# A change to a kernel

A Trainium2 kernel in raw Bass. Each change is traced through the code before it is run; then its result is given, and at the end why.

## The inputs

From the reference program:

~~~python
kernel_name = 'mk_xattn_seq_d1_seqx_r4_8f152c'
~~~

The reference program's inputs, by name, type and shape:

~~~text
x: float32 [8, 512, 256]
ctx_1024: float32 [8, 512, 256]
L0_xattn_scorer_logits: float32 [1, 512]
L0_xattn_ln1_g: float32 [256]
L0_xattn_ln1_b: float32 [256]
L0_xattn_c_attn_w: float32 [256, 768]
L0_xattn_c_attn_b: float32 [768]
L0_xattn_attn_proj_w: float32 [256, 256]
L0_xattn_attn_proj_b: float32 [256]
L0_xattn_lnx_g: float32 [256]
L0_xattn_lnx_b: float32 [256]
L0_xattn_q_attn_w: float32 [256, 256]
L0_xattn_q_attn_b: float32 [256]
L0_xattn_x_kv_w: float32 [256, 512]
L0_xattn_x_kv_b: float32 [512]
L0_xattn_x_proj_w: float32 [256, 256]
L0_xattn_x_proj_b: float32 [256]
L0_xattn_ln2_g: float32 [256]
L0_xattn_ln2_b: float32 [256]
L0_xattn_fc_w: float32 [256, 1024]
L0_xattn_fc_b: float32 [1024]
L0_xattn_mlp_proj_w: float32 [1024, 256]
L0_xattn_mlp_proj_b: float32 [256]
~~~

## The kernel

This version passes the check below. Parts that the changes do not touch are left out, as marked.

~~~python
from contextlib import ExitStack
import numpy as np
# ... lines 3 to 8 stand in the diff
AX = mybir.AxisListType
P = 128
NB, T, H = 8, 512, 256
NH = 16
HD = H // NH
INNER = 4 * H
EPS = 1e-5
SCALE = HD ** -0.5
TB = T // P
HC = H // P
FC = INNER // P
GH = 4
NG = NH // GH
HP = NH // HC
# ... lines 23 to 34 stand in the diff
COLS = {}
for _name, _n in (("ln1_g", HC), ("ln1_b", HC), ("lnx_g", HC), ("lnx_b", HC), ("ln2_g", HC),
                  ("ln2_b", HC), ("q1", HC), ("k1", HC), ("q2", HC), ("k2", HC), ("fc_b", FC)):
    COLS[_name] = (sum(n for _, n in COLS.values()), _n)
NCOL = sum(n for _, n in COLS.values())
ROWS = ("v1", "proj1", "v2", "proj2", "mlp")
TILES = 3
# ... lines 42 to 56 stand in the diff
UNUSUAL = {
    ("Y", 0): """0:dq1 0:dk1 0:dR 8:v1.0 9:v1.1""",
    ("X", 1): """0:tc.0< 0:tc.1< 0:R1< 0:ta1.0< 2:ta1.1< 4:p1.0< 5:p1.1< 7:k2.0< 9:k2.1< 12:v2.0 14:v2.1
            16:tx.0< 17:tx.1< 19:q2.0< 21:q2.1< 21:dq2 21:dk2 20:L1 22:R2 27:t1.0 28:t1.1 30:q1.0
# ... lines 61 to 67 left out
            12:y.2 12:u.6 12:f.7 12:u.7""",
    ("Y", NB + 1): """0:G.3 0:y.3 0:ma.0 0:m.0 0:ma.1 0:m.1 0:ma.2 0:m.2 0:ma.3 2:m.3""",
}
OFFSET = {"L1": 1, "t1": 1, "q1": 1, "k1": 1, "v1": 1, "dq1": 1, "dk1": 1,
# ... lines 72 to 78 stand in the diff
        beat, _, names = word.partition(":")
        for name in names.split(","):
            off = -1 if name.endswith("<") else 0
            name, _, part = name.rstrip("<").partition(".")
# ... lines 83 to 88 left out
def other(name):
    return name[0] + ("2" if name[1] == "1" else "1")
class Attn:
    def __init__(self, kind, like, i):
        off = 0 if kind == "self" else -1
        self.kind, self.like, self.b = kind, like + off, i + off
        if kind == "self":
            self.n = 0 if self.like == 0 else 2 * self.b - 1
        else:
            self.n = 2 * NB - 1 if self.like == NB - 1 else 2 * self.b + 2
# ... lines 99 to 102 left out
def items(like, i):
    slots = [("Y", like - 1, i - 1), ("X", like, i), ("Y", like, i), ("X", like + 1, i + 1)]
    around = [attention_of(*s) for s in slots]
    for s, slot in ((1, "X"), (2, "Y")):
        def fixed(name, position, part=None):
            at, tile = around[s + position // BEATS], position % BEATS
            if at is not None:
                yield name, tile if part is None else part, at.like, at.b, at, tile // GT
# ... lines 111 to 120 stand in the diff
                    yield from fixed("ON", beat - GT)
                elif what == "plan":
                    for name, part, blike, b in plan[beat]:
                        yield name, part, blike, b, None, None
def is_dense(name):
    return name not in ("M", "S", "PV", "R1", "R2", "R3", "L1", "u", "G", "y", "ma", "dR", "dq1", "dk1", "dq2", "dk2")
STARTED, BEFORE, _count = {}, {}, {}
for _like in range(FIRST, END + 1):
    STARTED[_like] = dict(_count)
    BEFORE[_like] = sum(n for key, n in _count.items() if "." not in key and is_dense(key))
# ... lines 131 to 152 stand in the diff
MAX_TILES = ((3,), (2,), (1, 0))
EXP_TILES = ((0,), (1,), (2, 3))
def widths(kind):
    return [min(T, P * (q + 1) + LAST[kind]) for q in range(TB)]
def block_kernel(nc, x, ctx, logits, w_qkv, w_proj1, w_q2, w_kv2, w_proj2, w_fc, w_mlp, cols, rows, out):
    with ExitStack() as stack:
        def sb(name, shape, dt=F32):
            return stack.enter_context(nc.sbuf_tensor(name, shape, dt))
        def sem(name):
            return stack.enter_context(nc.semaphore(name))
        max_scores = stack.enter_context(nc.psum_tensor("max_scores", [P, MAX_BANKS, T], F32))
        scores = stack.enter_context(nc.psum_tensor("scores", [P, EXP_BANKS, T], F32))
        pv_out = stack.enter_context(nc.psum_tensor("pv_out", [P, T], F32))
# ... lines 166 to 170 left out
        proj2_w = sb("proj2_w", [P, HC, H])
        fc_w = sb("fc_w", [P, HC, INNER])
        mlp_w = sb("mlp_w", [P, FC, H])
# ... lines 174 to 181 stand in the diff
        hold = sb("hold", [P, TB, H])
        hidden2 = sb("hidden2", [P, TB, H])
        normed = sb("normed", [P, TB, H])
        attn_out = sb("attn_out", [P, TB, H])
        feat_a = sb("feat_a", [P, HC, T])
        feat_b = sb("feat_b", [P, HC, T])
# ... lines 188 to 206 stand in the diff
        recip = sb("recip", [P, 2, TB, GH])
        stats = sb("stats", [P, TB, 6])
        mean_var = sb("mean_var", [P, TB, 2])
# ... lines 210 to 216 left out
        consts_pool = sem("consts_pool")
        consts_dve = sem("consts_dve")
        const_rows_loaded = sem("const_rows_loaded")
        bias_rows_loaded = sem("bias_rows_loaded")
# ... lines 221 to 224 left out
        stack_loaded = {n: sem(f"{n}_stacked") for n in ("q1", "k1", "q2", "k2")}
        max_loaded = sem("max_loaded")
        dense_made = sem("dense_made")
        max_scores_made = sem("max_scores_made")
        max_scores_read = sem("max_scores_read")
        scores_made = sem("scores_made")
        exp_done = sem("exp_done")
# ... lines 232 to 246 stand in the diff
        inner_ready = sem("inner_ready")
        square_ready = sem("square_ready")
        cubic_ready = sem("cubic_ready")
        tanh_ready = sem("tanh_ready")
        gelu_ready = sem("gelu_ready")
        out_ready = sem("out_ready")
        resid_ready = {n: sem(f"{n}_added") for n in ("R1", "R2", "R3")}
        stats_ready = {n: sem(f"stats_{n}") for n in ("t1", "tx", "t2")}
        aggr_ready = {n: sem(f"aggr_{n}") for n in ("t1", "tx", "t2")}
        norm_step = {n: sem(f"norm_step_{n}") for n in ("t1", "tx", "t2")}
# ... lines 257 to 266 stand in the diff
        def gate(eng, sem_, value):
            eng.wait_ge(sem_, value)
            eng.sem_inc(gates_passed, 1)
        def iterations(eng, body, after_first=None):
            for like in range(FIRST, END):
                body(like, like)
                if like == FIRST and after_first:
                    after_first()
# ... lines 275 to 287 stand in the diff
                return sum_ready[name], b * 2 + part + 1
# ... lines 289 to 297 stand in the diff
                w = widths(kind)[TB - 1 - k]
                found.append((at, T - w, w))
                at += w
            return found
        @block.sync
        def _(sp):
            sp.dma_start(x_in[:], x[0].rearrange("(t p) h -> p t h", p=P)).then_inc(x_loaded, 16)
            sp.dma_start(col[:], cols).then_inc(params_loaded, 16)
            sp.dma_start(qkv_w[:], w_qkv.rearrange("(c p) n -> p c n", p=P)).then_inc(qkv_loaded, 16)
            sp.dma_start(row[:], rows.partition_broadcast(P)).then_inc(params_loaded, 16)
            sp.dma_start(key_bias[:], logits).then_inc(params_loaded, 16)
            for dst, src in ((proj1_w, w_proj1), (kv2_w, w_kv2), (q2_w, w_q2), (proj2_w, w_proj2),
# ... lines 310 to 325 stand in the diff
                        wait(sp, resid_ready["R2"], seen("R2"))
                        sp.dma_start(hidden1[:], x[b].rearrange("(t p) h -> p t h", p=P)).then_inc(resid_loaded, 16)
                    if name == "tc" and part == HC - 1 and blike < NB - 1:
                        wait(sp, turned["tc"], (b + 1) * HC)
                        if blike + 2 < NB:
                            sp.dma_start(x_in[:], x[b + 2].rearrange("(t p) h -> p t h", p=P)).then_inc(x_loaded, 16)
                        else:
                            sp.dma_start(x_in[:], ctx[NB - 1].rearrange("(t p) h -> p t h", p=P)).then_inc(ctx_loaded, 16)
                    if name == "t1" and part == HC - 1:
# ... lines 335 to 337 left out
                        else:
                            sp.dma_start(x_in[:], x[1].rearrange("(t p) h -> p t h", p=P)).then_inc(x_loaded, 16)
                    if name in ("dq1", "dk1", "dq2", "dk2"):
                        name = name[1:]
                        kind = "self" if name[1] == "1" else "cross"
                        dst = (q_stack if name[0] == "q" else k_stack)[kind]
                        if kind == "cross":
                            sp.wait_ge(hi[name], (b + 1) * HC)
                        if blike > 0:
# ... lines 347 to 363 stand in the diff
            iterations(sp, body, key_bias_rows)
            sp.wait_ge(out_stored, NB * TB * 16)
        @block.tensor
        def _(pe):
            pe.wait_ge(consts_pool, POOL_CONSTS)
            pe.wait_ge(qkv_loaded, 16)
            def turn(dst, src, part, ready=None, before=0):
                for t in range(TB):
                    if ready and part == 0:
                        pe.wait_ge(ready, before + t + 1)
                    last = pe.transpose(dst[:, t * P:(t + 1) * P], src[:, t, part * P:(part + 1) * P], ident[:])
                return last
            def by_feature(dst, w, at, src):
                for c in range(HC):
                    last = pe.matmul(dst, w[:, c, at:at + P], src[:, c, :], start=(c == 0), stop=(c == HC - 1))
                return last
            def by_token(dst, src, w, at, t, some=range(HC), chunks=HC):
                for c in some:
                    last = pe.matmul(dst, src[:, c, t * P:(t + 1) * P], w[:, c, at:at + H],
                                     start=(c == 0), stop=(c == chunks - 1))
                return last
            def body(like, i):
                k = 0
                recent = [x_ for x_ in items(like - 1, i - 1) if is_dense(x_[0])] if like > FIRST else []
                def claim():
                    if len(recent) >= 2:
                        wait(pe, *released(recent[-2]))
                    return (BEFORE[like] + k) % 2
# ... lines 392 to 430 stand in the diff
                        pe.wait_ge(masked, at.n * NH * 2 + (g + 1) * GH * 2 - (TB - 1 - part))
                        if part == 0:
                            if g == 0:
                                pe.wait_ge(v_ready["v1" if at.kind == "self" else "v2"], (at.b + 1) * 2)
                        c0, q0, w = prob_cols(at.kind)[part]
                        for j in range(GH):
                            head = g * GH + j
                            last = pe.matmul(pv_out[32 * j:32 * j + 32, q0:T],
# ... lines 439 to 443 left out
                    if name == "ma":
                        bank = claim()
                        pe.wait_ge(gelu_ready, b * PAIRS + PAIRS // 2)
                        by_token(dense[:, bank, 0:H], inner, mlp_w, 0, part, range(FC // 2), FC)
                    if not is_dense(name):
                        continue
                    bank = (BEFORE[like] + k) % 2 if name == "m" else claim()
                    recent.append(item)
# ... lines 452 to 459 stand in the diff
                            last = pe.transpose(d[:, t * P:(t + 1) * P], o_turn[:, t * P:(t + 1) * P], ident[:])
                    elif name in ("t1", "tx", "t2"):
                        last = turn(d, x_in if name == "t1" else normed, part, norm_ready[name], b * TB)
                    elif name == "tc":
                        pe.wait_ge(ctx_loaded, (b + 1) * 16)
                        last = turn(d, x_in, part)
                    elif name in ("ta1", "ta2"):
# ... lines 467 to 469 left out
                        last = turn(d, attn_out, part)
                    elif name in ("q1", "k1"):
                        pe.wait_ge(turned["t1"], (b + 1) * HC)
                        last = by_feature(d, qkv_w, (name == "k1") * H + part * P, feat_a)
# ... lines 474 to 492 left out
                    else:
                        pe.wait_ge(gelu_ready, (b + 1) * PAIRS)
                        last = by_token(d[:, 0:H], inner, mlp_w, 0, part, range(FC // 2, FC), FC)
# ... lines 496 to 500 left out
        def _(act):
            act.wait_ge(consts_pool, POOL_CONSTS)
            nc.scalar.activation(o_turn[:, 0:TB], minus_half[:], ACT.Exp)
            act.wait_ge(params_loaded, 3 * 16)
            def column(name, part):
# ... lines 506 to 526 stand in the diff
                    elif name in ("t1", "tx", "t2"):
                        ln = {"t1": "ln1", "tx": "lnx", "t2": "ln2"}[name]
                        act.wait_ge(dense_made, made)
# ... lines 530 to 535 left out
                    elif name in hi:
                        if part == 0:
                            for n in "12":
                                wait(act, stack_loaded[name[0] + n], seen("d" + name[0] + n) * 96)
                        act.wait_ge(dense_made, made)
                        nc.scalar.activation(parts[name[0]][:, 0, part, :], d, ACT.Identity,
                                             bias=column(name, part)).then_inc(hi[name], 1)
                    elif name == "f":
                        act.wait_ge(dense_made, made)
                        nc.scalar.activation(inner[:, part, :], d, ACT.Identity,
# ... lines 546 to 555 stand in the diff
                        act.wait_ge(cubic_ready, b * FC + 2 * part + 2)
                        nc.scalar.activation(gelu_temp[part], gelu_temp[part], ACT.Tanh,
                                             scale=GELU_CUBIC * (2 / np.pi) ** 0.5).then_inc(tanh_ready, 1)
# ... lines 559 to 561 left out
                body(like, i)
            iterations(act, counted)
        @block.vector
# ... lines 565 to 586 stand in the diff
            def bias_row(name):
                return row[:, ROWS.index(name), :]
            def statistics(name, src, b, seen):
                wait(dve, norm_step["t1"], seen("L1") * 4)
                wait(dve, norm_step["tx"], seen("p1.1") * 4)
                wait(dve, norm_step["t2"], seen("p2.1") * 4)
                for t in range(TB):
                    last = nc.vector.bn_stats(stats[:, t, :], src[:, t, :])
                last.then_inc(stats_ready[name], 1)
                gate(dve, stats_ready[name], b + 1)
                for t in range(TB):
# ... lines 598 to 604 stand in the diff
                        d = dense[:, (BEFORE[like] + k) % 2, :]
                        k += 1
                    if name == "L1":
# ... lines 608 to 636 stand in the diff
                        nc.vector.reciprocal(recip[:, g % 2], o[:, :, :, HD]).then_inc(recip_ready, 1)
                        dve.wait_ge(recip_ready, at.n * NG + g + 1)
                        dst = attn_out[:, :, g * GH * HD:(g + 1) * GH * HD]
                        nc.vector.tensor_tensor(dst.rearrange("p q (h e) -> p q h e", h=GH), o[:, :, :, 0:HD],
# ... lines 641 to 655 stand in the diff
                        for t in range(2):
                            at_ = (2 * part + t) * VROW
                            dst = v_ones[kind][:, at_:at_ + VROW].rearrange("p (h e) -> p h e", e=VW)[:, :, 0:HD]
                            last = nc.vector.tensor_tensor(
                                dst, d[:, t * H:(t + 1) * H].rearrange("p (h e) -> p h e", e=HD),
                                bias_row(name).rearrange("p (h e) -> p h e", e=HD), ALU.add)
                        last.then_inc(v_ready[name], 1)
# ... lines 663 to 682 left out
                    elif name == "u":
# ... lines 684 to 686 left out
                        nc.vector.scalar_tensor_tensor(out=v, in0=v, scalar=1 / GELU_CUBIC, in1=inner[:, part, :],
                                                       op0=ALU.add, op1=ALU.mult).then_inc(cubic_ready, 1)
                    elif name == "y":
                        dve.wait_ge(tanh_ready, b * PAIRS + part + 1)
                        v = inner[:, 2 * part:2 * part + 2, :]
                        nc.vector.scalar_tensor_tensor(out=v, in0=gelu_temp[part], scalar=1.0, in1=v,
                                                       op0=ALU.add, op1=ALU.mult).then_inc(gelu_ready, 1)
            iterations(dve, body, split_key_bias)
# ... lines 695 to 710 stand in the diff
                                               .to_broadcast([P, TB, H]), ALU.add)
            def normalise(name, dst, src, b):
                gate(pool, aggr_ready[name], b + 1)
                nc.gpsimd.tensor_scalar(var_eps[:], mean_var[:, :, 1], EPS, None, ALU.add).then_inc(norm_step[name], 1)
# ... lines 715 to 724 left out
            def body(like, i):
                for (name, part, blike, b, at, g), seen in ordered(like, i):
# ... lines 727 to 737 left out
                    elif name == "p1" and part == 1:
                        wait(pool, gelu_ready, seen("y"))
                        wait(pool, turned["t2"], seen("t2"))
                        normalise("tx", normed, hidden1, b)
                    elif name == "p2" and part == 1:
                        wait(pool, turned["tx"], seen("tx"))
                        normalise("t2", normed, hidden2, b)
# ... lines 745 to 766 stand in the diff
           L0_xattn_x_proj_b, L0_xattn_ln2_g, L0_xattn_ln2_b, L0_xattn_fc_w, L0_xattn_fc_b,
           L0_xattn_mlp_proj_w, L0_xattn_mlp_proj_b):
    import concourse.bacc as bacc
# ... lines 770 to 796 left out
    args = [nc.dram_tensor(n, a.shape, mybir.dt.from_np(a.dtype), kind="ExternalInput").ap()
            for n, a in arrays.items()]
    args.append(nc.dram_tensor("out_y", (NB, T, H), F32, kind="ExternalOutput").ap())
    block_kernel(nc, *args)
    return run_bass_kernel_spmd(nc, [arrays], core_ids=[0]).results[0]["out_y"]
~~~

## The check

Each version is built for the chip and then run in the instruction-level simulator with its race detector on. The run must end, and the outputs must be finite and agree with the reference within bounds. A version can fail by a data race, a semaphore race, a deadlock, NaN or inf, wrong values, a read of memory that it has not written, or a refusal by the build. The simulator fills memory that was never written with NaN and refuses most reads of bytes that still belong to an earlier tile.

## Change 1, to the kernel above

~~~diff
--- before.py
+++ after.py
@@ -3,6 +3,7 @@
 import concourse.bass as bass
 from concourse import mybir
 F32 = mybir.dt.float32
+F32R = mybir.dt.float32r
 BF16 = mybir.dt.bfloat16
 ACT = mybir.ActivationFunctionType
 ALU = mybir.AluOpType
@@ -23,12 +24,14 @@
 VW = HD + 1
 VROW = NH * VW
 VALL = TB * VROW + 32 - VW
-NEG = -3.0e38
-STACK = 6 * HD
+STACK = 3 * HD
 LAST = {"self": 0, "cross": 2}
-KMAX = {"self": STACK, "cross": STACK + 3}
+KMAX = {"self": STACK, "cross": STACK + 2}
 KALL = {kind: KMAX[kind] + 2 for kind in KMAX}
-PARTS = {"q": (0, 1, 0, 1, 2, 0), "k": (0, 0, 1, 1, 0, 2)}
+PARTS = {"q": (0, 1, 0), "k": (0, 0, 1)}
+HALF = P // 2
+STEP_Q = (2.0 ** 26, 2.0 ** -47)
+STEP_K = (-2.0 ** 27, -2.0 ** 100)
 PAIRS = FC // 2
 GELU_CUBIC = 0.044715
 TP = 2
@@ -42,15 +45,15 @@
 GT = GH * TILES
 BEATS = NG * GT
 LEAD = GT + 6
-PV_AT, ON_AT, MT_AFTER = (3, 5, 7, 8), 10, 2
+PV_AT, ON_AT, MT_AFTER = {4: (0, 1), 7: (2, 3)}, 10, 2
 BEAT = ("M", "S", "PV", "MT", "ON", "plan")
 MAX_BANKS, EXP_BANKS = 3, 2
 PLAN = {
-    "X": """0:dq2 0:dk2 1:L1 2:ma.3 4:m.3 8:v2.0 9:v2.1 11:t1.0 12:ta2.0 13:ta2.1 14:t1.1 15:p2.0
+    "X": """0:dq2 9:dk2 1:L1 2:ma.3 4:m.3 8:v2.0 9:v2.1 11:t1.0 12:ta2.0 13:ta2.1 14:t1.1 15:p2.0
             17:p2.1 18:R2 19:q1.0 22:q1.1 24:k1.0 26:k1.1 26:t2.0 27:t2.1 31:f.0 33:u.0 33:f.1 35:u.1
             35:f.2 36:G.0 38:y.0 38:u.2 38:f.3 39:R3 41:u.3 41:f.4 42:G.1 43:u.4 43:f.5 44:y.1 46:u.5
             46:f.6 46:G.2""",
-    "Y": """0:dq1 0:dk1 0:u.6 0:y.2 0:f.7 0:dR 2:u.7 3:G.3 5:y.3 4:R1 8:v1.0 8:v1.1 11:tc.0 12:ta1.0
+    "Y": """0:dq1 9:dk1 0:u.6 0:y.2 0:f.7 0:dR 2:u.7 3:G.3 5:y.3 4:R1 8:v1.0 8:v1.1 11:tc.0 12:ta1.0
             14:tc.1 14:ta1.1 16:p1.0 17:p1.1 20:k2.0 21:k2.1 22:ma.0 24:m.0 26:tx.0 27:tx.1 29:q2.0
             32:q2.1 35:ma.1 37:m.1 43:ma.2 45:m.2""",
 }
@@ -72,7 +75,7 @@
           "tc": 0, "k2": 0, "ta1": 0, "dR": 0, "R1": 0, "p1": 0, "tx": 0, "q2": 0,
           "v2": -1, "R2": -1, "R3": -2, "dq2": -1, "dk2": -1,
           "ta2": -2, "p2": -2, "t2": -2, "f": -2, "u": -2, "G": -2, "y": -2, "ma": -2, "m": -2}
-FIRST, LOOP_FROM, LOOP_TO, END = -1, 3, NB - 2, NB + 2
+FIRST, END = -1, NB + 2
 def planned(slot, like, i):
     beats = [[] for _ in range(BEATS)]
     for word in UNUSUAL.get((slot, like), PLAN[slot]).split():
@@ -111,10 +114,11 @@
         plan = planned(slot, like, i)
         for beat in range(BEATS):
             for what in BEAT:
-                if what in "MS":
+                if what in "MS" and beat % 2 == 0:
                     yield from fixed(what, beat + (LEAD if what == "M" else 0))
                 elif what == "PV" and beat % GT in PV_AT:
-                    yield from fixed("PV", beat - beat % GT - GT, PV_AT.index(beat % GT))
+                    for kb in PV_AT[beat % GT]:
+                        yield from fixed("PV", beat - beat % GT - GT, kb)
                 elif what == "MT" and (beat + LEAD) % GT == MT_AFTER - 1:
                     yield from fixed("MT", beat + LEAD - GT)
                 elif what == "ON" and beat % GT == ON_AT:
@@ -131,22 +135,16 @@
     for _item in items(_like, _like) if _like < END else ():
         for _key in (_item[0], f"{_item[0]}.{_item[1]}"):
             _count[_key] = _count.get(_key, 0) + 1
-PER_LOOP = BEFORE[LOOP_FROM + 1] - BEFORE[LOOP_FROM]
-assert PER_LOOP % 2 == 0
 class Seen:
-    def __init__(self, like, i):
-        self.like, self.i, self.within = like, i, {}
+    def __init__(self, like):
+        self.like, self.within = like, {}
     def after(self, name, part):
         for key in (name, f"{name}.{part}"):
             self.within[key] = self.within.get(key, 0) + 1
     def __call__(self, name):
-        n = STARTED[self.like].get(name, 0) + self.within.get(name, 0)
-        if isinstance(self.i, int):
-            return n
-        assert n > 0, name
-        return n + (self.i - LOOP_FROM) * (STARTED[LOOP_FROM + 1][name] - STARTED[LOOP_FROM][name])
+        return STARTED[self.like].get(name, 0) + self.within.get(name, 0)
 def ordered(like, i):
-    seen = Seen(like, i)
+    seen = Seen(like)
     for item in items(like, i):
         yield item, seen
         seen.after(item[0], item[1])
@@ -174,8 +172,8 @@
         col = sb("col", [P, NCOL])
         row = sb("row", [P, len(ROWS), H])
         ident = sb("ident", [P, P])
-        ident_b = sb("ident_b", [P, P], BF16)
-        mask = sb("mask", [P, T + LAST["cross"]], BF16)
+        step_q = sb("step_q", [P, P], BF16)
+        step_k = sb("step_k", [P, P + 2], BF16)
         minus_half = sb("minus_half", [P, TB])
         x_in = sb("x_in", [P, TB, H])
         hidden1 = sb("hidden1", [P, TB, H])
@@ -188,19 +186,17 @@
         inner = sb("inner", [P, FC, T])
         key_bias = inner[0:1, 0, :]
         key_rest = inner[0:1, 1:3, :]
-        key_parts = inner[0:1, 3:5, :].bitcast(BF16).rearrange("p a (b t) -> p (a b) t", t=T)
-        signs_both = inner[0:3, 5, :].bitcast(BF16)
-        signs = {"minus": signs_both[:, 0:T], "plus": signs_both[:, T:2 * T]}
-        parts = {s: sb(f"parts_{s}", [P, 3, HC, T], BF16) for s in "qk"}
-        rest = {s: sb(f"rest_{s}", [P, HC, T]) for s in "qk"}
-        gelu_temp = [normed[:].rearrange("p t h -> p (t h)").rearrange("p (c t) -> p c t", t=T), rest["q"][:], rest["k"][:]]
-        gelu_temp.append(gelu_temp[0])
-        q_stack = {k: sb(f"q_stack_{k}", [KALL[k], NH, T], BF16) for k in KALL}
-        k_stack = {k: sb(f"k_stack_{k}", [KALL[k], NH, T], BF16) for k in KALL}
+        key_parts = inner[0:1, 3:5, :]
+        signs = {"minus": inner[0:2, 5, :], "plus": inner[0:2, 6, :]}
+        parts = {s: sb(f"parts_{s}", [P, 2, HC, T], F32R) for s in "qk"}
+        gelu_more = sb("gelu_more", [P, 2, T])
+        gelu_temp = 2 * [normed[:].rearrange("p t h -> p (t h)").rearrange("p (c t) -> p c t", t=T), gelu_more[:]]
+        q_stack = {k: sb(f"q_stack_{k}", [P, NH // 2, T], F32R) for k in KALL}
+        k_stack = {k: sb(f"k_stack_{k}", [P, NH // 2, T], F32R) for k in KALL}
         v_ones = {k: sb(f"v_ones_{k}", [P, VALL]) for k in KALL}
         row_max = sb("row_max", [P, 2, GH * TB])
-        max_parts = sb("max_parts", [P, 2 * GH * TB], BF16)
-        max_rows = sb("max_rows", [2 * GH * TB, P], BF16)
+        max_hi = sb("max_hi", [GH * TB, P], F32R)
+        max_lo = sb("max_lo", [GH * TB, P], F32R)
         WMAX = sum(widths("cross"))
         probs = sb("probs", [P, 2 * GH, WMAX])
         o_turn = sb("o_turn", [P, T])
@@ -232,15 +228,12 @@
         masked = sem("masked")
         pv_done = sem("pv_done")
         o_copied = sem("o_copied")
-        max_hi = sem("max_hi")
-        max_split = sem("max_split")
-        max_rows_ready = sem("max_rows_ready")
+        max_hi_ready = sem("max_hi_ready")
+        max_lo_ready = sem("max_lo_ready")
         recip_ready = sem("recip_ready")
         attn_ready = sem("attn_ready")
         turned = {n: sem(f"{n}_turned") for n in ("t1", "tc", "tx", "t2", "ta1", "ta2")}
         hi = {n: sem(f"{n}_hi") for n in stack_loaded}
-        remains = {n: sem(f"{n}_rest") for n in stack_loaded}
-        mid = {n: sem(f"{n}_mid") for n in stack_loaded}
         lo = {n: sem(f"{n}_lo") for n in stack_loaded}
         v_ready = {n: sem(f"{n}_ready") for n in ("v1", "v2")}
         sum_ready = {n: sem(f"{n}_sum") for n in ("p1", "p2")}
@@ -257,10 +250,6 @@
         norm_ready = {n: sem(f"norm_{n}") for n in ("t1", "tx", "t2")}
         gates_passed = sem("gates_passed")
         block = stack.enter_context(nc.Block())
-        def dense_of(like, i):
-            if LOOP_FROM <= like < LOOP_TO:
-                return BEFORE[LOOP_FROM] + (i - LOOP_FROM) * PER_LOOP
-            return BEFORE[like]
         def wait(eng, sem_, value):
             if not (isinstance(value, int) and value <= 0):
                 eng.wait_ge(sem_, value)
@@ -275,13 +264,13 @@
         def released(item):
             name, part, _, b, at, g = item
             if name == "MT":
-                return max_rows_ready, at.n * NG + g + 1
+                return max_lo_ready, at.n * NG + g + 1
             if name == "ON":
                 return attn_ready, at.n * NG + g + 1
             if name in turned:
                 return turned[name], b * HC + part + 1
-            if name in remains:
-                return remains[name], b * HC + part + 1
+            if name in lo:
+                return lo[name], b * HC + part + 1
             if name in v_ready:
                 return v_ready[name], b * 2 + part + 1
             if name in sum_ready:
@@ -289,9 +278,9 @@
             if name == "f":
                 return square_ready, b * FC + part + 1
             return out_ready, b * TB + part + 1
-        def mask_of(kind, q):
-            at = T - P * (q + 1) + LAST["cross"] - LAST[kind]
-            return mask[:, at:at + widths(kind)[q]]
+        def mask_of(kind, q, half):
+            at = LAST["cross"] - LAST[kind]
+            return step_k[half * HALF:(half + 1) * HALF, at:at + widths(kind)[q] - P * q]
         def prob_cols(kind):
             at, found = 0, []
             for k in range(TB):
@@ -310,16 +299,18 @@
                              (fc_w, w_fc), (mlp_w, w_mlp)):
                 sp.dma_start(dst[:], src.rearrange("(c p) n -> p c n", p=P)).then_inc(weights_loaded, 16)
             sp.wait_ge(consts_pool, POOL_CONSTS)
-            for dst, src in ((k_stack["self"][KMAX["self"]:KALL["self"], :, :], signs["minus"][0:2, :]),
-                             (k_stack["cross"][KMAX["cross"]:KALL["cross"], :, :], signs["minus"][0:2, :]),
-                             (q_stack["cross"][STACK:KMAX["cross"], :, :], signs["plus"][:])):
-                sp.dma_start(dst, src.unsqueeze(1).to_broadcast([src.shape[0], NH, T])
-                             ).then_inc(const_rows_loaded, 16)
+            for half in (0, HALF):
+                for dst, src in ((k_stack["self"][half + KMAX["self"]:half + KALL["self"], :, :], signs["minus"]),
+                                 (k_stack["cross"][half + KMAX["cross"]:half + KALL["cross"], :, :], signs["minus"]),
+                                 (q_stack["cross"][half + STACK:half + KMAX["cross"], :, :], signs["plus"])):
+                    sp.dma_start(dst.bitcast(F32), src.unsqueeze(1).to_broadcast([2, NH // 2, T])
+                                 ).then_inc(const_rows_loaded, 16)
             def key_bias_rows():
                 sp.wait_ge(consts_dve, DVE_CONSTS)
-                for r in range(3):
-                    sp.dma_start(k_stack["cross"][STACK + r:STACK + r + 1, :, :],
-                                 key_parts[0:1, r:r + 1, :].to_broadcast([1, NH, T])).then_inc(bias_rows_loaded, 16)
+                for half in (0, HALF):
+                    for r in range(2):
+                        sp.dma_start(k_stack["cross"][half + STACK + r:half + STACK + r + 1, :, :].bitcast(F32),
+                                     key_parts[0:1, r:r + 1, :].to_broadcast([1, NH // 2, T])).then_inc(bias_rows_loaded, 16)
             def body(like, i):
                 for (name, part, blike, b, at, g), seen in ordered(like, i):
                     if name == "dR":
@@ -347,17 +338,23 @@
                             before = Attn(kind, blike - 1 + (kind == "cross"), b - 1 + (kind == "cross"))
                             wait(sp, scores_made, (before.n + 1) * BEATS)
                         src = parts[name[0]]
-                        for p_, ready in ((0, hi), (1, mid), (2, lo)):
+                        for p_, ready in ((0, hi), (1, lo)):
                             if ready is not hi or kind == "self":
                                 sp.wait_ge(ready[name], (b + 1) * HC)
                             for r, which in enumerate(PARTS[name[0]]):
-                                if which == p_:
-                                    sp.dma_start(dst[r * HD:(r + 1) * HD, :, :],
-                                                 src[:, p_].rearrange("p c t -> p (c t)")).then_inc(stack_loaded[name], 16)
+                                for c in range(HC):
+                                    if which == p_:
+                                        row0 = c * HALF + r * HD
+                                        sp.dma_start(dst[row0:row0 + HD, :, :].bitcast(F32),
+                                                     src[:, p_, c].bitcast(F32)).then_inc(stack_loaded[name], 16)
                     if name == "MT":
-                        sp.wait_ge(max_rows_ready, at.n * NG + g + 1)
-                        sp.dma_start(q_stack[at.kind][KMAX[at.kind]:KALL[at.kind], g * GH:(g + 1) * GH, :],
-                                     max_rows[:]).then_inc(max_loaded, 16)
+                        pairs, n = slice(g * GH // 2, (g + 1) * GH // 2), GH * TB // 2
+                        for r, (ready, rows_) in enumerate(((max_hi_ready, max_hi), (max_lo_ready, max_lo))):
+                            sp.wait_ge(ready, at.n * NG + g + 1)
+                            for half in range(2):
+                                row0 = half * HALF + KMAX[at.kind] + r
+                                sp.dma_start(q_stack[at.kind][row0:row0 + 1, pairs, :].bitcast(F32),
+                                             rows_[half * n:(half + 1) * n, :].bitcast(F32)).then_inc(max_loaded, 16)
                     if name == "m":
                         sp.wait_ge(out_ready, b * TB + part + 1)
                         sp.dma_start(out[b, part * P:(part + 1) * P, :], hidden2[:, part, :]).then_inc(out_stored, 16)
@@ -392,39 +389,43 @@
                 for item in items(like, i):
                     name, part, blike, b, at, g = item
                     if name == "M":
-                        head, r = part // TILES, part % TILES
+                        pair, r = part // (2 * TILES), part // 2 % TILES
                         if part == 0:
                             n = "1" if at.kind == "self" else "2"
                             pe.wait_ge(stack_loaded["q" + n], (at.b + 1) * 6 * 16)
                             pe.wait_ge(stack_loaded["k" + n], (at.b + 1) * 6 * 16)
                             if at.kind == "self" and at.like == 0:
-                                pe.wait_ge(const_rows_loaded, 3 * 16)
-                                pe.wait_ge(consts_dve, 1)
+                                pe.wait_ge(const_rows_loaded, 6 * 16)
                             if at.kind == "cross" and at.like == 0:
-                                pe.wait_ge(bias_rows_loaded, 3 * 16)
-                        rows_ = KMAX[at.kind]
+                                pe.wait_ge(bias_rows_loaded, 4 * 16)
                         W = widths(at.kind)
-                        bank = part % MAX_BANKS
-                        wait(pe, max_scores_read, at.n * BEATS + part + 1 - MAX_BANKS)
+                        wait(pe, max_scores_read, at.n * BEATS + part + 2 - MAX_BANKS)
                         c0 = 0
                         for q in MAX_TILES[r]:
-                            last = pe.matmul(max_scores[:, bank, c0:c0 + W[q]],
-                                             q_stack[at.kind][0:rows_, head, q * P:(q + 1) * P],
-                                             k_stack[at.kind][0:rows_, head, 0:W[q]], start=True, stop=True)
+                            for half in range(2):
+                                rows_ = slice(half * HALF, half * HALF + KMAX[at.kind])
+                                pe.matmul(max_scores[:, (part + half) % MAX_BANKS, c0:c0 + W[q]],
+                                          q_stack[at.kind][rows_, pair, q * P:(q + 1) * P],
+                                          k_stack[at.kind][rows_, pair, 0:W[q]], start=True, stop=False)
+                            for half in range(2):
+                                last = pe.matmul(max_scores[:, (part + half) % MAX_BANKS, c0 + q * P:c0 + W[q]],
+                                                 step_q[half * HALF:(half + 1) * HALF, :],
+                                                 mask_of(at.kind, q, half), start=False, stop=True)
                             c0 += W[q]
                         last.then_inc(max_scores_made, 1)
                     elif name == "S":
-                        head, r = part // TILES, part % TILES
+                        pair, r = part // (2 * TILES), part // 2 % TILES
                         if part % GT == 0:
-                            pe.wait_ge(max_loaded, (at.n * NG + g + 1) * 16)
-                        rows_ = KALL[at.kind]
-                        wait(pe, exp_done, at.n * BEATS + part + 1 - EXP_BANKS)
+                            pe.wait_ge(max_loaded, (at.n * NG + g + 1) * 4 * 16)
+                        wait(pe, exp_done, at.n * BEATS + part + 2 - EXP_BANKS)
                         c0 = 0
                         for kb in EXP_TILES[r]:
                             _, q0, w = prob_cols(at.kind)[kb]
-                            last = pe.matmul(scores[:, part % EXP_BANKS, c0:c0 + w],
-                                             k_stack[at.kind][0:rows_, head, kb * P:(kb + 1) * P],
-                                             q_stack[at.kind][0:rows_, head, q0:T], start=True, stop=True)
+                            for half in range(2):
+                                rows_ = slice(half * HALF, half * HALF + KALL[at.kind])
+                                last = pe.matmul(scores[:, (part + half) % EXP_BANKS, c0:c0 + w],
+                                                 k_stack[at.kind][rows_, pair, kb * P:(kb + 1) * P],
+                                                 q_stack[at.kind][rows_, pair, q0:T], start=True, stop=True)
                             c0 += w
                         last.then_inc(scores_made, 1)
                     elif name == "PV":
@@ -452,8 +453,8 @@
                     k += 1
                     d = dense[:, bank, :]
                     if name == "MT":
-                        pe.wait_ge(max_split, at.n * NG + g + 1)
-                        last = pe.transpose(d.bitcast(BF16)[0:2 * GH * TB, 0:P], max_parts[:], ident_b[:])
+                        pe.wait_ge(max_scores_read, at.n * BEATS + (g + 1) * GT)
+                        last = pe.matmul(d[0:GH * TB, 0:P], row_max[:, g % 2, :], ident[:], start=True, stop=True)
                     elif name == "ON":
                         pe.wait_ge(o_copied, at.n * NG + g + 1)
                         for t in range(TB):
@@ -506,21 +507,23 @@
                 at = COLS[name][0] + part
                 return col[:, at:at + 1]
             def body(like, i):
-                made = dense_of(like, i)
+                made = BEFORE[like]
                 for (name, part, blike, b, at, g), seen in ordered(like, i):
                     if is_dense(name):
                         made = made + 1
                         d = dense[:, (BEFORE[like] + is_first[0]) % 2, :]
                         is_first[0] += 1
                     if name == "S":
-                        head, r = part // TILES, part % TILES
+                        pair, r = part // (2 * TILES), part // 2 % TILES
                         if part % GT == 0:
                             wait(act, pv_done, at.n * NG + g - 1)
                         cols_ = prob_cols(at.kind)
                         c0, w = cols_[EXP_TILES[r][0]][0], sum(cols_[kb][2] for kb in EXP_TILES[r])
-                        act.wait_ge(scores_made, at.n * BEATS + part + 1)
-                        nc.scalar.activation(probs[:, head % (2 * GH), c0:c0 + w], scores[:, part % EXP_BANKS, 0:w],
-                                             ACT.Exp, scale=SCALE).then_inc(exp_done, 1)
+                        act.wait_ge(scores_made, (at.n * BEATS + part) // 2 + 1)
+                        for half in range(2):
+                            nc.scalar.activation(probs[:, (2 * pair + half) % (2 * GH), c0:c0 + w],
+                                                 scores[:, (part + half) % EXP_BANKS, 0:w],
+                                                 ACT.Exp, scale=SCALE).then_inc(exp_done, 1)
                     elif name == "PV" and part == TB - 1:
                         act.wait_ge(pv_done, at.n * NG + g + 1)
                         nc.scalar.copy(o_turn[:], pv_out[:]).then_inc(o_copied, 1)
@@ -546,10 +549,7 @@
                                              bias=column("fc_b", part)).then_inc(inner_ready, 1)
                         pair = part // 2
                         if part % 2 == 0:
-                            wait(act, gelu_ready, b * PAIRS + (pair == 3))
-                            if pair in (1, 2):
-                                for n in "12":
-                                    wait(act, lo["qk"[pair - 1] + n], seen("qk"[pair - 1] + n))
+                            wait(act, gelu_ready, b * PAIRS + max(pair - 1, 0))
                         nc.scalar.activation(gelu_temp[pair][:, part % 2, :], d, ACT.Square,
                                              bias=column("fc_b", part)).then_inc(square_ready, 1)
                     elif name == "G":
@@ -565,22 +565,14 @@
         def _(dve):
             for kind in KALL:
                 nc.vector.memset(v_ones[kind][:], 1.0)
-            dve.wait_ge(consts_pool, POOL_CONSTS)
-            nc.vector.tensor_copy(ident_b[:], ident[:]).then_inc(consts_dve, 1)
             def split_key_bias():
                 dve.wait_ge(params_loaded, 3 * 16)
-                steps = (
-                    lambda: nc.vector.tensor_scalar_mul(key_bias[:], key_bias[:], 1.0 / SCALE),
-                    lambda: nc.vector.tensor_copy(key_parts[:, 0, :], key_bias[:]),
-                    lambda: nc.vector.tensor_tensor(key_rest[:, 0, :], key_bias[:], key_parts[:, 0, :], ALU.subtract),
-                    lambda: nc.vector.tensor_copy(key_parts[:, 1, :], key_rest[:, 0, :]),
-                    lambda: nc.vector.tensor_tensor(key_rest[:, 1, :], key_rest[:, 0, :], key_parts[:, 1, :], ALU.subtract),
-                    lambda: nc.vector.tensor_copy(key_parts[:, 2, :], key_rest[:, 1, :]),
-                )
-                for n, step in enumerate(steps):
-                    if n:
-                        dve.wait_ge(consts_dve, n + 1)
-                    step().then_inc(consts_dve, 1)
+                nc.vector.tensor_scalar_mul(key_bias[:], key_bias[:], 1.0 / SCALE).then_inc(consts_dve, 1)
+                dve.wait_ge(consts_dve, 1)
+                nc.vector.tensor_copy(key_parts[:, 0, :].bitcast(F32R), key_bias[:]).then_inc(consts_dve, 1)
+                dve.wait_ge(consts_dve, 2)
+                nc.vector.tensor_tensor(key_parts[:, 1, :].bitcast(F32R), key_bias[:], key_parts[:, 0, :],
+                                        ALU.subtract).then_inc(consts_dve, 1)
             def column(name, part):
                 at = COLS[name][0] + part
                 return col[:, at:at + 1]
@@ -598,7 +590,7 @@
                     last = nc.vector.bn_aggr(mean_var[:, t, :], stats[:, t, :])
                 last.then_inc(aggr_ready[name], 1)
             def body(like, i):
-                made, k = dense_of(like, i), 0
+                made, k = BEFORE[like], 0
                 for (name, part, blike, b, at, g), seen in ordered(like, i):
                     if is_dense(name):
                         made = made + 1
@@ -608,29 +600,27 @@
                         dve.wait_ge(x_loaded, (b + 1) * 16)
                         statistics("t1", x_in, b, seen)
                     elif name == "M":
-                        j, r = part // TILES % GH, part % TILES
+                        j, r = part // (2 * TILES) % (GH // 2), part // 2 % TILES
                         W = widths(at.kind)
-                        dve.wait_ge(max_scores_made, at.n * BEATS + part + 1)
-                        c0 = 0
-                        for q in MAX_TILES[r]:
-                            c = j * TB + q
-                            tile = max_scores[:, part % MAX_BANKS, c0:c0 + W[q]]
-                            last = nc.vector.tensor_tensor_reduce(
-                                out=tile, in0=tile, in1=mask_of(at.kind, q), scale=1.0, scalar=NEG, op0=ALU.add, op1=ALU.max,
-                                accum_out=row_max[:, g % 2, c:c + 1])
-                            c0 += W[q]
-                        last.then_inc(max_scores_read, 1)
-                        if part % GT == GT - 1:
-                            n = GH * TB
-                            dve.wait_ge(max_scores_read, at.n * BEATS + (g + 1) * GT)
-                            nc.vector.tensor_copy(max_parts[:, 0:n], row_max[:, g % 2, :]).then_inc(max_hi, 1)
-                            dve.wait_ge(max_hi, at.n * NG + g + 1)
-                            nc.vector.tensor_tensor(max_parts[:, n:2 * n], row_max[:, g % 2, :], max_parts[:, 0:n],
-                                                    ALU.subtract).then_inc(max_split, 1)
+                        if part % GT == 0:
+                            wait(dve, max_lo_ready, at.n * NG + g - 1)
+                        dve.wait_ge(max_scores_made, (at.n * BEATS + part) // 2 + 1)
+                        for half in range(2):
+                            c0 = 0
+                            for q in MAX_TILES[r]:
+                                c = (half * GH // 2 + j) * TB + q
+                                last = nc.vector.tensor_reduce(row_max[:, g % 2, c:c + 1],
+                                                               max_scores[:, (part + half) % MAX_BANKS, c0:c0 + W[q]],
+                                                               AX.X, ALU.max)
+                                c0 += W[q]
+                            last.then_inc(max_scores_read, 1)
                     elif name == "MT":
                         dve.wait_ge(dense_made, made)
-                        wait(dve, max_loaded, (at.n * NG + g) * 16)
-                        nc.vector.tensor_copy(max_rows[:], d.bitcast(BF16)[0:2 * GH * TB, 0:P]).then_inc(max_rows_ready, 1)
+                        wait(dve, max_loaded, (at.n * NG + g) * 4 * 16)
+                        top = d[0:GH * TB, 0:P]
+                        nc.vector.tensor_copy(max_hi[:], top).then_inc(max_hi_ready, 1)
+                        dve.wait_ge(max_hi_ready, at.n * NG + g + 1)
+                        nc.vector.tensor_tensor(max_lo[:], top, max_hi[:].bitcast(F32), ALU.subtract).then_inc(max_lo_ready, 1)
                     elif name == "ON":
                         o = d.rearrange("p (q h e) -> p q h e", q=TB, h=GH)
                         dve.wait_ge(dense_made, made)
@@ -641,15 +631,11 @@
                                                 recip[:, g % 2].unsqueeze(3).to_broadcast([P, TB, GH, HD]),
                                                 ALU.mult).then_inc(attn_ready, 1)
                     elif name in hi:
-                        n = b * HC + part + 1
-                        wait(dve, lo[name], b * HC)
-                        wait(dve, lo[other(name)], seen(other(name)))
-                        dve.wait_ge(hi[name], n)
-                        nc.vector.scalar_tensor_tensor(out=rest[name[0]][:, part, :], in0=d, scalar=column(name, part),
-                                                       in1=parts[name[0]][:, 0, part, :], op0=ALU.add,
-                                                       op1=ALU.subtract).then_inc(remains[name], 1)
-                        dve.wait_ge(remains[name], n)
-                        nc.vector.tensor_copy(parts[name[0]][:, 1, part, :], rest[name[0]][:, part, :]).then_inc(mid[name], 1)
+                        dve.wait_ge(hi[name], b * HC + part + 1)
+                        both = parts[name[0]]
+                        nc.vector.scalar_tensor_tensor(out=both[:, 1, part, :], in0=d, scalar=column(name, part),
+                                                       in1=both[:, 0, part, :].bitcast(F32), op0=ALU.add,
+                                                       op1=ALU.subtract).then_inc(lo[name], 1)
                     elif name in v_ready:
                         dve.wait_ge(dense_made, made)
                         kind = "self" if name == "v1" else "cross"
@@ -695,16 +681,27 @@
         @block.gpsimd
         def _(pool):
             nc.gpsimd.memset(ident[:], 0.0).then_inc(consts_pool, 1)
-            nc.gpsimd.memset(mask[:], 0.0).then_inc(consts_pool, 1)
+            nc.gpsimd.memset(step_q[:], 0.0).then_inc(consts_pool, 1)
+            nc.gpsimd.memset(step_k[:], 0.0).then_inc(consts_pool, 1)
             nc.gpsimd.memset(minus_half[:], -0.5).then_inc(consts_pool, 1)
-            nc.gpsimd.memset(signs["minus"][:], -1.0).then_inc(consts_pool, 1)
-            nc.gpsimd.memset(signs["plus"][:], 1.0).then_inc(consts_pool, 1)
-            pool.wait_ge(consts_pool, 5)
+            nc.gpsimd.memset(signs["minus"], -1.0).then_inc(consts_pool, 1)
+            nc.gpsimd.memset(signs["plus"], 1.0).then_inc(consts_pool, 1)
+            pool.wait_ge(consts_pool, 6)
             nc.gpsimd.affine_select(out=ident[:], in_=ident[:], compare_op=ALU.not_equal, fill=1.0, base=0,
                                     pattern=[[-1, P]], channel_multiplier=1).then_inc(consts_pool, 1)
-            nc.gpsimd.affine_select(out=mask[:], in_=mask[:], compare_op=ALU.is_ge, fill=NEG,
-                                    base=T - P + LAST["cross"], pattern=[[-1, T + LAST["cross"]]],
-                                    channel_multiplier=1).then_inc(consts_pool, 1)
+            for n, (fill, base) in enumerate(((STEP_Q[0], 0), (STEP_Q[0], P), (STEP_Q[1], -1), (STEP_Q[1], P - 1))):
+                pool.wait_ge(consts_pool, 7 + n)
+                nc.gpsimd.affine_select(out=step_q[:], in_=step_q[:], compare_op=ALU.not_equal, fill=fill, base=base,
+                                        pattern=[[1, P]], channel_multiplier=-2).then_inc(consts_pool, 1)
+            def steps_of_keys(base, n):
+                for more, (compare, fill) in enumerate(((ALU.is_ge, STEP_K[1]), (ALU.not_equal, STEP_K[0]))):
+                    pool.wait_ge(consts_pool, n + more)
+                    nc.gpsimd.affine_select(out=step_k[:], in_=step_k[:], compare_op=compare, fill=fill, base=base,
+                                            pattern=[[-1, P + 2]], channel_multiplier=2).then_inc(consts_pool, 1)
+            steps_of_keys(3 - P, 11)
+            pool.wait_ge(consts_pool, 13)
+            nc.gpsimd.memset(step_k[0:HALF, :], 0.0).then_inc(consts_pool, 1)
+            steps_of_keys(3, 14)
             pool.wait_ge(consts_pool, POOL_CONSTS)
             def add_row(dst, src, name):
                 return nc.gpsimd.tensor_tensor(dst, src, row[:, ROWS.index(name):ROWS.index(name) + 1, :]
@@ -745,22 +742,18 @@
                     elif name == "R3":
                         pool.wait_ge(norm_ready["t2"], (b + 1) * TB)
                         add_row(hidden2[:], hidden2[:], "mlp").then_inc(resid_ready["R3"], 1)
-                    elif name in lo:
-                        pool.wait_ge(mid[name], b * HC + part + 1)
-                        nc.gpsimd.tensor_tensor(parts[name[0]][:, 2, part, :], rest[name[0]][:, part, :],
-                                                parts[name[0]][:, 1, part, :], ALU.subtract).then_inc(lo[name], 1)
-                    elif name == "S" and part % (2 * TILES) >= TILES:
-                        gate(pool, exp_done, at.n * BEATS + part + 1)
-                        s0 = (part // TILES - 1) % (2 * GH)
-                        for kb in EXP_TILES[part % TILES]:
+                    elif name == "S":
+                        gate(pool, exp_done, at.n * BEATS + part + 2)
+                        s0 = 2 * (part // (2 * TILES)) % (2 * GH)
+                        for kb in EXP_TILES[part // 2 % TILES]:
                             c0, q0, _ = prob_cols(at.kind)[kb]
                             v = probs[:, s0:s0 + 2, c0:c0 + P]
                             nc.gpsimd.affine_select(out=v, in_=v, compare_op=ALU.is_ge, fill=0.0,
                                                     base=q0 - kb * P + LAST[at.kind], pattern=[[0, 2], [1, P]],
                                                     channel_multiplier=-1).then_inc(masked, 1)
             iterations(pool, body)
-DVE_CONSTS = 7
-POOL_CONSTS = 7
+DVE_CONSTS = 3
+POOL_CONSTS = 16
 def kernel(x, ctx_1024, L0_xattn_scorer_logits, L0_xattn_ln1_g, L0_xattn_ln1_b, L0_xattn_c_attn_w,
            L0_xattn_c_attn_b, L0_xattn_attn_proj_w, L0_xattn_attn_proj_b, L0_xattn_lnx_g, L0_xattn_lnx_b,
            L0_xattn_q_attn_w, L0_xattn_q_attn_b, L0_xattn_x_kv_w, L0_xattn_x_kv_b, L0_xattn_x_proj_w,
~~~

### Trace

1. The hunks in order.
   - F32R is added.
   - Constants: STACK=48, KMAX 48/50, KALL 50/52, two-part PARTS, HALF=64, STEP_Q and STEP_K.
   - Plan: PV_AT becomes a dict; dk1 and dk2 move to beat 9.
   - `items` yields M and S on even beats only, with two PV parts per PV beat.
   - Loop bookkeeping (LOOP_FROM, PER_LOOP, dense_of) is removed.
   - Buffers: `step_q`/`step_k` replace `mask` and `ident_b`; `parts` and the stacks become F32R; `gelu_more` replaces `rest`; `max_hi`/`max_lo` replace `max_parts`/`max_rows`.
   - Semaphores: `max_hi_ready` and `max_lo_ready` come in; remains and mid go.
   - `released` and `mask_of` change.
   - SP: constant rows, stack DMAs and max-row DMAs are per half.
   - PE: M, S and MT issue pairs of halves.
   - ACT: two exponentials per S item, and a new gelu wait.
   - DVE: key-bias split, `tensor_reduce` maxima, MT split, lo part.
   - Pool: step constants, and masking for each S item.

2. Item counts. GH=4, TILES=3, so GT=12; NG=4, so BEATS=48. `if what in "MS" and beat % 2 == 0:` gives parts 0, 2, ..., 46 of each attention, which is 24 M items and 24 S items. LEAD=18 is even, so M parts are even too. On odd beats the branch falls to the other names, none of which matches "M" or "S".

3. Max banks. Part p uses banks p%3 and (p+1)%3, last used by half-tiles p-3 and p-2. PE waits for `max_scores_read` >= 48n+p-1. DVE increments once per half, so p-1 reads cover indices 0..p-2. Part 2 uses banks 2 and 0 and waits for 1, the read of bank 0. Part 46 waits for 45. The wait also separates the two row tiles that take turns on a bank. Within one part, half 0 and half 1 write different banks.

4. Accumulation in the max banks. For r=2, self, q=1 writes columns 0:256 with start, then the step matmul adds to 128:256. q=0 then starts at 256:384. Its start clears the whole bank's bits, but group q=1 is already complete and its data stays, as the Trainium skill states in PSUM — Partial Sum Buffer. The step matmul of q=0 then adds on 256:384, where its own group has set the bits. Cross widths are 130, 258, 386 and 512, and 258+130=388 fits the bank. `mask_of` gives 128 columns from 2 (self), 130 from 0 (cross) or 128 for cross q=3. All lie inside `step_k`.

5. Do the step constants mask correctly? Row p of `step_q` has 2^26 at query 2p and 2^-47 at 2p+1. For self, key j' meets -2^27 at j'=2p+1 and -2^100 beyond. Query 2p gets -2^53 at its first forbidden key and -2^126 beyond; query 2p+1 gets -2^-20 at its own key and -2^53 beyond. All are finite, with negligible damage. The second `steps_of_keys` on rows 64 and up tests 131-j, positive for all j up to 129, so it leaves them alone. Pool increments: 6 memsets, 7, 8 to 11, 12 and 13, 14, 15 and 16. That equals POOL_CONSTS=16.

6. Stack loads. PARTS has three entries and HC=2, so a name gets six DMAs, 96 counts, matching `(at.b + 1) * 6 * 16` and `* 96`. Constants: two halves by three is 6 DMAs; bias rows 2 by 2 is 4. Both waits agree. Max rows: 4 DMAs per group, against `* 4 * 16`. Each source is [8, 128], 1024 values, and the destination is one row of two pairs by 512, also 1024. Column c=(half*2+j)*4+q gives that order.

7. Space. `parts` grows from 12 to 16 KiB, while `rest` (8 KiB) gives way to `gelu_more` (4 KiB). Each stack stays at 16 KiB: 16*512*2 equals 8*512*4. The small constants nearly cancel. No growth of note.

8. Who consumes `scores_made`? PE has `last.then_inc(scores_made, 1)` after both loops, so one increment per S item: 24 per attention. ACT waits for `(at.n * BEATS + part) // 2 + 1`: part 0 waits for 24n+1 and part 46 for 24n+24. ACT was converted. `exp_done` rises twice per item: PE's wait for 48n+p and Pool's for 48n+p+2 agree.

9. There is one more consumer, on SP in front of the stack DMAs: `wait(sp, scores_made, (before.n + 1) * BEATS)`. It stands as unchanged context in the hunk, with BEATS still 48. Is it reachable at an impossible value? The guard is `if blike > 0:`. For dq1 of block 1, `before = Attn("self", 0, 0)`, so n=0, and SP waits for `scores_made` >= 48. Attention 0 supplies only 24.

10. Can later attentions supply the other 24? Self block 1 has n = 2*1-1 = 1; its S items would bring the count to exactly 48. But its M part 0 needs `pe.wait_ge(stack_loaded["q1"], (at.b + 1) * 6 * 16)` = 192. Only block 0's 96 have arrived, since block 1's six DMAs stand after the SP wait. The next attention, cross block 0, has n = 2 and stands behind it in PE's program order. PE waits for SP and SP waits for PE. Even earlier, SP is stopped at dq1 of block 1, so any MT row DMA behind it also stays unissued.

11. Could another increment lift the count? The printed S branch is the only one that increments `scores_made`; the left-out PE lines are not seen. ACT's own converted threshold expects exactly 24n + part//2 + 1, so extra increments would break that pacing. Block 0 itself is not caught, because blike=0 skips the wait.

12. The remaining places, briefly. MT waits for `max_scores_read` at 48n+12(g+1), which two increments per M item reach. DVE guards reuse of `row_max` slot g%2 with `max_lo_ready` >= 4n+g-1, the completion of group g-2. `gelu_temp` pair 2 waits for one y and pair 3 for two, which frees each alternating buffer. F32R destinations are written by ACT or DVE, or by DMA with both sides viewed as F32, so no DMA casts. The Trainium skill does not say how the builder checks F32R operands; a refusal there is only a small possibility.

13. Weighing: bank reuse, masking and constant counts close. The unhalved SP threshold is missed on every schedule: 48 demanded where 24 can exist before SP moves. The run is expected to stop at the reload of block 1's q1 stack, before any output comparison. A hang is the forecast.

Verdict before the run: it deadlocks (chance of passing: 4 in 100).

### Result

The version deadlocked.

~~~text
DeadlockException: Deadlock detected!
simulate(): machine quiescent with 29 timeline(s) still parked — deadlock:
  core 0 I-10733: parked on SemWait { wait: SyncWait { sync_type: semaphore, id: 117, ant_name: Some("max_scores_made"), wait_mode: sem_ge_imm, wait_value: Some(25), wait_reg: None }, receive_overhead_ns: 7 }
  core 0 I-120: parked on SemWait { wait: SyncWait { sync_type: semaphore, id: 119, ant_name: Some("scores_made"), wait_mode: sem_ge_imm, wait_value: Some(48), wait_reg: None }, receive_overhead_ns: 0 }
  core 0 I-1304: parked on SemWait { wait: SyncWait { sync_type: semaphore, id: 111, ant_name: Some("q1_stacked"), wait_mode: sem_ge_imm, wait_value: Some(192), wait_reg: None }, receive_overhead_ns: 12 }
[cut]
~~~

## Trying a fix

Steps 9 and 10 found this fault: the `scores_made` wait for 48 is SP's, the `q1_stacked` wait for 192 is PE's, and the `max_scores_made` wait for 25 is DVE's, downstream. The message is cut after these. The SP threshold has to be halved; every other printed threshold agrees.

~~~diff
--- before.py
+++ after.py
@@ -337,5 +337,5 @@
                         if blike > 0:
                             before = Attn(kind, blike - 1 + (kind == "cross"), b - 1 + (kind == "cross"))
-                            wait(sp, scores_made, (before.n + 1) * BEATS)
+                            wait(sp, scores_made, (before.n + 1) * BEATS // 2)
                         src = parts[name[0]]
                         for p_, ready in ((0, hi), (1, lo)):
~~~

Attention n ends at 24(n + 1) increments of `scores_made`, which the halved wait now asks for, so the reload still follows the last read of the old stack. The patch adds no buffer and no increment. The remaining risk is a race or wrong values in later blocks that the early stop hid, such as reuse of `pv_out` or `gelu_temp`; the printed waits appear to cover both. Chance of passing: 82 in 100.

The patched version passed the check.

The run confirms the halved threshold: the deadlock is gone and the outputs agree with the reference, though the patched version was not run on a chip. The patch cures the fault and gives up nothing of the change. SP still waits for the earlier attention's last S item, and the printed lines show no other place to mend. No run tested the change's other hunks alone.

## Why change 1 failed

A semaphore threshold must be reachable by increments that do not stand behind the wait itself; the code and the message give this rule. Before the change the same SP line was right, because an S item on every beat raised the semaphore once.

A chip would hang too: the Trainium skill (Debugging Trainium Hangs) names unsatisfiable semaphore waits as a cause of hangs. Not run on a chip.

The trace in hindsight. The forecast before change 1's run was right, and steps 8 to 10 decided it.

Step 1 is false in one detail: the new `MT` branch on PE issues a single matmul, `last = pe.matmul(d[0:GH * TB, 0:P], row_max[:, g % 2, :], ident[:], start=True, stop=True)`, and only M and S issue pairs of halves. The forecast does not rest on it.

Step 11 leaned partly on left-out PE lines; the message settles that doubt, since SP was still parked at 48 and so no left-out line had lifted the count that far. Step 12's doubt about the builder's F32R checks is settled for the builder, since the program reached the simulator. The patched version's pass also bears out, in the simulator only, the bank waits, the masking and the counts that the trace had closed.

To carry over. When a change alters how many times a semaphore is raised, as here where one S item issues two tiles and raises it once, list every wait on that semaphore on every engine, including unchanged lines and buffer-reuse guards on the DMA queue, and recompute each threshold against the new number of increments.
